# A change to a kernel

A Trainium2 kernel in raw Bass. Each change is traced through the code before it is run; then its result is given, and at the end why.

## The inputs

From the reference program:

~~~python
kernel_name = 'mk_macaron_d2_jaxref_r8_e0b0c8'
~~~

The reference program's inputs, by name, type and shape:

~~~text
L0_attn_x: float32 [4, 512, 128]
L0_attn_wq: float32 [128, 128]
L0_attn_wk: float32 [128, 128]
L0_attn_wv: float32 [128, 128]
L0_attn_out_w: float32 [128, 128]
L0_attn_out_b: float32 [128]
L0_ffn_q_node_w: float32 [15, 128]
L0_ffn_q_node_b: float32 [15]
L0_ffn_q_w1: float32 [16, 128, 64]
L0_ffn_q_b1: float32 [16, 64]
L0_ffn_q_w2: float32 [16, 64, 128]
L0_ffn_q_b2: float32 [16, 128]
L0_ffn_k_node_w: float32 [15, 128]
L0_ffn_k_node_b: float32 [15]
L0_ffn_k_w1: float32 [16, 128, 64]
L0_ffn_k_b1: float32 [16, 64]
L0_ffn_k_w2: float32 [16, 64, 128]
L0_ffn_k_b2: float32 [16, 128]
L0_ffn_v_node_w: float32 [15, 128]
L0_ffn_v_node_b: float32 [15]
L0_ffn_v_w1: float32 [16, 128, 64]
L0_ffn_v_b1: float32 [16, 64]
L0_ffn_v_w2: float32 [16, 64, 128]
L0_ffn_v_b2: float32 [16, 128]
L1_attn_norm_w: float32 [128]
L1_attn_W_in: float32 [128, 512]
L1_attn_conv_w: float32 [256, 4]
L1_attn_conv_b: float32 [256]
L1_attn_W_x: float32 [256, 96]
L1_attn_W_dt: float32 [64, 256]
L1_attn_b_dt: float32 [256]
L1_attn_A_log: float32 [256, 16]
L1_attn_D: float32 [256]
L1_attn_W_out: float32 [256, 128]
L1_ffn_gate_w: float32 [8, 128]
L1_ffn_gate_bias: float32 [8]
L1_ffn_w1: float32 [8, 256, 128]
L1_ffn_w2: float32 [8, 128, 256]
L1_ffn_w3: float32 [8, 256, 128]
L1_ffn_sw1: float32 [256, 128]
L1_ffn_sw2: float32 [128, 256]
L1_ffn_sw3: float32 [256, 128]
~~~

## The kernel

This version passes the check below. Parts that the changes do not touch are left out, as marked.

~~~python
from contextlib import ExitStack
import numpy as np
import concourse.bass as bass
from concourse import mybir
F32 = mybir.dt.float32
F32R = mybir.dt.float32r
BF16 = mybir.dt.bfloat16
ALU = mybir.AluOpType
ACT = mybir.ActivationFunctionType
AX_X = mybir.AxisListType.X
P = 128
T = 512
NT = T // P
BATCHES = 4
PAIRS = BATCHES // 2
LEAVES, LEAF_W, TREES = 16, 64, 3
M1 = LEAVES * LEAF_W // P
STEPS = TREES * M1
EXPERTS, MLPS = 8, 9
MSTEPS = MLPS * 2
HEADS, DH, SLOTS = 16, 8, 6
NSTATE, NHALF = 16, 2
# ... lines 23 to 25 left out
LAYERS = ["ffn", "mha", "ffn", "moe", "mamba", "moe"]
UNITS = [(kind, batch) for kind in LAYERS for batch in range(2)]
COUNT = {kind: sum(1 for u in UNITS if u[0] == kind) for kind in LAYERS}
COUNT["unit"], COUNT["pair"] = len(UNITS), 1
PART_RUNS = [(0, 3, 0), (3, 2, 1), (5, 1, 2)]
QUADS = HEADS // 4
SLOTS_4 = [(0, 0, 4)] + [(qt, h, n) for qt, n in ((1, 2), (2, 1), (3, 1)) for h in range(0, 4, n)]
# ... lines 33 to 35 left out
def heads_plan():
    early, rate = NS1 + 9, 1.6
    jobs = [("slot", n) for n in range(QUADS * NS1)]
    for quad in range(QUADS):
        jobs.insert((quad + 1) * NS1 + quad + 2, ("turn", quad))
    plan = {-1: jobs[:early]}
    for step in range(NS2):
        at = [int(early + rate * (step + n)) for n in range(2)]
        plan[step] = jobs[at[0]:at[1]]
        if step % STEPS_4 == 5 and step > STEPS_4:
            plan[step].append(("rows", step // STEPS_4 - 1))
    plan[NS2] = [("rows", QUADS - 1)]
    return plan
# ... lines 49 to 66 stand in the diff
MAX_ROW = SLOTS * DH
class Signal:
    def __init__(self, sem, kind, per, step=1):
        self.sem, self.kind, self.per, self.step = sem, kind, per, step
        self.made = 0
    def by(self, instruction):
# ... lines 73 to 79 stand in the diff
def program(nc, A, out):
    with ExitStack() as ctx:
        def sb(name, shape, dt=F32, stack=ctx):
            return stack.enter_context(nc.sbuf_tensor(name, shape, dt))
        def sem(name):
            return ctx.enter_context(nc.semaphore(name))
        bank = ctx.enter_context(nc.psum_tensor("bank", [P, 8, T], F32))
# ... lines 87 to 95 left out
        owT = sb("owT", [P, P])
        out_b = sb("out_b", [P, P])
        half = sb("half", [P, NT, EXPERTS])
        euler = sb("euler", [P, NT, EXPERTS])
# ... lines 100 to 105 stand in the diff
        conv_b, b_dt, d_skip = col[:, 13:15], col[:, 15:17], col[:, 17:19]
        amat = sb("amat", [P, NHALF, NSTATE])
        gate_b = sb("gate_b", [P, EXPERTS])
        tri = sb("tri", [P, EXPERTS, EXPERTS])
        ident = sb("ident", [P, P])
# ... lines 111 to 114 left out
        X = sb("X", [P, 2, NT, P])
# ... lines 116 to 129 left out
        cparts = sb("cparts", [P, NT, 96], BF16)
# ... lines 131 to 135 left out
        stage_m8 = sb("stage_m8", [P, 6 * P], F32, s)
# ... lines 137 to 156 left out
        f_vT = sb("f_vT", [P, T], F32, s)
# ... lines 158 to 160 left out
        f_s = sb("f_s", [P, 5, NT], F32, s)
# ... lines 162 to 174 left out
        rope = sb("rope", [P, 2, T], F32, s)
# ... lines 176 to 187 left out
        n_xp = sb("n_xp", [P, NHALF, T + 4], F32, s)
        n_xc = sb("n_xc", [P, NHALF, T], F32, s)
# ... lines 190 to 202 left out
        n_cv = n_cor = n_hc
        n_abs, n_u, n_ln, n_low, n_pos = n_db, n_h, n_da, n_cs, n_dtx
        stack_dram = nc.dram_tensor("stack_dram", [2, 2, P // 2, HEADS // 2, T], BF16, kind="Internal").ap()
        max_dram = nc.dram_tensor("max_dram", [QUADS, 12, T], BF16, kind="Internal").ap()
        signals = []
        def sig(name, kind, per, step=1):
# ... lines 209 to 214 stand in the diff
        pair_done = sem("pair_done")
        low_done = sem("low_done")
        bias_act = sem("bias_act")
        bias_dve = sem("bias_dve")
        amat_done = sem("amat_done")
        unit_done = sem("unit_done")
# ... lines 221 to 231 left out
        t_sc = sig("t_sc", "ffn", 1)
        t_bit = sig("t_bit", "ffn", 1)
        t_cnt = sig("t_cnt", "ffn", TREES)
        t_sel = sig("t_sel", "ffn", TREES)
# ... lines 236 to 241 left out
        f_s1 = sig("f_s1", "ffn", STEPS)
        f_hi = sig("f_hi", "ffn", STEPS)
        f_lo = sig("f_lo", "ffn", STEPS)
        f_s2 = sig("f_s2", "ffn", STEPS)
        f_evh = sig("f_evh", "ffn", TREES)
        f_evl = sig("f_evl", "ffn", 2)
        f_vtr = sig("f_vtr", "ffn", 1)
        f_vok = sig("f_vok", "ffn", 1)
        f_sco = sig("f_sco", "ffn", NT)
        f_max = sig("f_max", "ffn", NT)
        f_prob = sig("f_prob", "ffn", NT)
        f_ptr = sig("f_ptr", "ffn", NT)
# ... lines 254 to 266 left out
        a_proj = sig("a_proj", "mha", 4)
        a_took = sig("a_took", "mha", 4)
        a_vpr = sig("a_vpr", "mha", 1)
        a_rotd = sig("a_rotd", "mha", 2)
        a_prt = sig("a_prt", "mha", 6)
        a_res = sig("a_res", "mha", 4)
        a_fill = sig("a_fill", "mha", 3)
        a_vok = sig("a_vok", "mha", 1)
        a_wr = sig("a_wr", "mha", 12, 16)
        a_ldq = [sig(f"a_ldq_{n}", "mha", 1, 16) for n in range(2)]
        a_ldk = [sig(f"a_ldk_{n}", "mha", 2, 16) for n in range(2)]
        a_rld = sig("a_rld", "pair", 1, 16)
        a_s1 = sig("a_s1", "mha", QUADS * NS1)
        a_m1 = sig("a_m1", "mha", QUADS * NS1)
        a_mpt = sig("a_mpt", "mha", QUADS)
        a_mtr = sig("a_mtr", "mha", QUADS)
        a_mok = sig("a_mok", "mha", QUADS)
        a_mwr = sig("a_mwr", "mha", QUADS, 16)
        a_mld = [sig(f"a_mld_{n}", "mha", 2, 16) for n in range(QUADS)]
        a_s2 = sig("a_s2", "mha", NS2)
        a_e2 = sig("a_e2", "mha", NS2)
        a_pv = sig("a_pv", "mha", 4 * NT)
        a_osb = sig("a_osb", "mha", 4)
        a_otr = sig("a_otr", "mha", 4)
        a_norm = sig("a_norm", "mha", 4)
        a_ctr = sig("a_ctr", "mha", 1)
        a_cok = sig("a_cok", "mha", 1)
        a_out = sig("a_out", "mha", 1)
# ... lines 295 to 301 stand in the diff
        n_bc1 = sig("n_bc1", "mamba", 1)
        n_bcp = sig("n_bcp", "mamba", 1)
        n_mids = sig("n_mids", "mamba", 1)
# ... lines 305 to 320 left out
        n_hcs = sig("n_hcs", "mamba", 2 * NSTATE)
        n_ya = sig("n_ya", "mamba", 2 * NSTATE)
        n_y = sig("n_y", "mamba", 2)
# ... lines 324 to 333 stand in the diff
            return (4, 5, 2, 3)[i % 4] if i < len(HEADS_PLAN[-1]) - 8 else 4 + i % 2
        def flat(ap):
            return ap.rearrange("p a b -> p (a b)")
        numbers = [x.num for x in (unit_done, x_in, x_out, dve_step)] + [x.sem.num for x in signals]
        assert numbers == list(range(unit_done.num, unit_done.num + len(numbers)))
        block = ctx.enter_context(nc.Block())
        NSMALL = 17
        @block.sync
        def _(sp):
            def load(dst, name, signal, part=slice(None)):
                sp.dma_start(dst, A[name][:, part] if name == "mw" else A[name]).then_inc(arrived[signal], 16)
            load(splits[0][2], "fw1", "fw1_in")
            load(stage_b[:], "bias", "bias_in")
            load(splits[1][2], "fw2", "fw2_in")
            small = [(stage_aw, "aw"), (stage_win, "win"), (stage_rw, "rw")] + \
                    [(t[:], name) for t, name in ((owT, "owT"), (wx, "wx"), (wdt, "wdt"), (wout, "wout"), (col, "col"),
                                                  (amat, "a_log"), (gate_b, "gate_b"), (tri, "tri"), (ident, "ident"),
                                                  (out_b, "out_b"), (cbf, "cbf"), (tree, "tree"), (pick, "pick"))]
            assert len(small) + 1 == NSMALL
            for dst, name in small:
                load(dst, name, "small_in")
            load(stage_m8[:], "mw", "small_in", slice(2 * HALF_MW, None))
            sp.wait_ge(low_done, 1)
            load(stage_ma, "mw", "mwa_in", slice(0, HALF_MW))
            sp.wait_ge(low_done, 2)
            load(stage_mb, "mw", "mwb_in", slice(HALF_MW, 2 * HALF_MW))
            for side, name in enumerate(("q_rows", "k_rows")):
                for odd in range(2):
                    sp.dma_start(stack_dram[side, odd, MAX_ROW:], A[name][:, odd]).then_inc(rows_in, 16)
            sp.wait_ge(rows_in, 64)
            with sp.Fori(0, PAIRS) as j:
                for p in range(2):
                    sp.dma_start(X[:, p], A["x"][bass.ds(j * 2 + p, 1)].rearrange("o t p d -> p (o t) d")) \
                        .then_inc(x_in, 16)
# ... lines 368 to 374 stand in the diff
                            if n == 1:
                                sp.wait_ge(a_ldk[0].sem, a_ldk[0].at(k, 1))
                            a_ldq[n].by(sp.dma_start(a_q[:, pairs], stack_dram[0].rearrange("o r h t -> (o r) h t")[:, pairs]))
                        for quad in range(QUADS):
                            sp.wait_ge(a_mok.sem, a_mok.at(k, quad))
                            a_mwr.by(sp.dma_start(max_dram[quad], a_mT))
                            sp.wait_ge(a_mwr.sem, a_mwr.at(k, quad))
                            for odd in range(2):
                                r = 64 * odd + MAX_ROW
                                a_mld[quad].by(sp.dma_start(a_q[r:r + 3, 2 * quad:2 * quad + 2],
                                                      max_dram[quad].rearrange("(c h o) t -> o c h t", c=3, o=2)[odd]))
# ... lines 386 to 392 stand in the diff
                            for slot, n, part in PART_RUNS:
                                for odd in range(2):
                                    src = a_parts[64 * odd:64 * odd + 64]
# ... lines 396 to 402 stand in the diff
                sp.sem_clear(range(numbers[0], numbers[-1] + 1))
                sp.sem_inc(pair_done, 1)
        @block.gpsimd
# ... lines 406 to 412 stand in the diff
                    return
                kind, p = UNITS[u]
                k = kth[u]
# ... lines 416 to 421 left out
                if stage in EXPS and kind == "moe" and UNITS[u - 1][0] == "moe":
# ... lines 423 to 425 left out
            def hand_over(u, i):
                if u + 1 < NU:
                    prologue(u + 1, stage_at(POOL_STAGES, i, UNITS[u + 1][0]))
            with pool.Fori(0, PAIRS) as j:
                prologue(0, "guess")
                for u, (kind, p) in enumerate(UNITS):
                    k = kth[u]
                    if kind == "ffn":
                        prologue(u + 1, "guess")
                    if kind == "moe":
                        for i in range(MSTEPS):
# ... lines 437 to 439 left out
                            hand_over(u, i)
                    if kind == "mha":
# ... lines 442 to 447 left out
                    if kind == "mamba":
                        n_fill.by(nc.gpsimd.memset(n_xp[:, :, 0:3], 0.0))
# ... lines 450 to 468 left out
        def _(act):
            def arrival(signal):
                act.wait_ge(arrived[signal], 16 * (NSMALL if signal == "small_in" else 1))
            def bias_part(first, src):
                bias_rows = biasw[first:P]
                nc.scalar.activation(bias_rows, src[first:P], ACT.Copy).then_inc(bias_act, 1)
# ... lines 475 to 492 left out
            act.drain().then_inc(setup_done, 1)
            act.wait_ge(setup_done, 3)
            def prologue(j, u, stage):
                if u == NU:
                    return
                kind, p = UNITS[u]
                k = kth[u]
                if stage == "high":
# ... lines 501 to 503 left out
                if stage == "exp 0" and kind == "moe" and UNITS[u - 1][0] != "moe":
# ... lines 505 to 507 left out
                if stage in HEAD_PARTS and kind == "mha":
                    side, c = divmod(HEAD_PARTS.index(stage), 3)
                    if c == 0:
                        act.wait_ge(a_rotd.sem, a_rotd.at(k, side))
                    else:
                        act.wait_ge(a_res.sem, a_res.at(k, 2 * side + c - 1))
                    if side == 1 and c == 0:
# ... lines 515 to 527 stand in the diff
                        f_evh.by(act.activation((f_q, f_k)[t][0][:], bank[:, 3 + t, :], ACT.Copy))
                    if i in (21, 23):
                        probs(j, k, (i - 21) // 2)
                    if i == 23:
# ... lines 532 to 537 stand in the diff
                probs(j, k, 3)
                copy_pT(j, k, 3)
            def probs(j, k, qt):
                act.wait_ge(f_max.sem, f_max.at(k, qt))
                if qt >= 2:
                    act.wait_ge(f_ptr.sem, f_ptr.at(k, qt - 2))
                f_prob.by(act.activation(f_p[:, qt % 2, :], bank[:, 5, :], ACT.Exp, bias=f_s[:, 1, qt:qt + 1],
                                         scale=LEAF_SCALE, accum_out=f_s[:, 2, qt:qt + 1]))
            def copy_pT(j, k, qt):
                act.wait_ge(f_ptr.sem, f_ptr.at(k, qt))
                f_pok.by(act.activation(f_pT[:, :, qt * P:(qt + 1) * P],
                                        bank[:, 6, :].rearrange("p (t q) -> p t q", t=NT), ACT.Copy))
            def moe(j, u, k):
                for i in range(MSTEPS + 1):
                    if i < MSTEPS:
# ... lines 553 to 555 left out
                        m_silu.by(act.activation(m_sl[:, i % 2, :], bank[:, i % 2, :], ACT.Silu))
# ... lines 557 to 561 left out
                    hand_over(j, u, i)
                act.wait_ge(m_s2.sem, m_s2.at(k, MSTEPS - 1))
                m_y.by(act.activation(m_yT[:], bank[:, 6, :], ACT.Copy))
            def mha(j, u, k):
# ... lines 566 to 570 left out
                hand_over(j, u, 5)
                max_rows(k, 0)
                for s_ in range(NS2):
# ... lines 574 to 582 left out
                    for job, n in HEADS_PLAN[s_]:
                        if job == "turn":
                            max_rows(k, n)
                    if s_ > HEAD_LAG + 5:
                        hand_over(j, u, s_ - HEAD_LAG)
# ... lines 588 to 590 left out
            def max_rows(k, quad):
# ... lines 592 to 594 left out
                b = job_bank(HEADS_JOBS.index(("turn", quad)))
# ... lines 596 to 601 left out
            def mamba(j, u, k):
                for m in range(2):
                    act.wait_ge(n_in.sem, n_in.at(k, m))
                    n_xps.by(act.activation(n_xp[:, m, 3:3 + T], bank[:, m, :], ACT.Copy))
                for m in range(2):
# ... lines 607 to 614 stand in the diff
                n_bc1.by(act.activation(n_bc[64:96], bank[64:96, 4, :], ACT.Copy))
                for m in range(2):
                    act.wait_ge(n_dtp.sem, n_dtp.at(k, m))
                    n_abss.by(act.activation(n_abs[:, m, :], bank[:, m, :], ACT.Abs, bias=b_dt[:, m:m + 1]))
# ... lines 619 to 621 left out
                n_lns.by(act.activation(n_ln[:], n_u[:], ACT.Ln, bias=1.0))
                act.wait_ge(n_dts.sem, n_dts.at(k, 0))
                for n in range(NSTATE):
# ... lines 625 to 632 left out
                    hand_over(j, u, n)
            def hand_over(j, u, i):
                if u + 1 < NU:
                    prologue(j, u + 1, stage_at(ACT_STAGES, i, UNITS[u + 1][0]))
            with act.Fori(0, PAIRS) as j:
                for stage in ACT_STAGES.values():
                    prologue(j, 0, stage)
                for u, (kind, p) in enumerate(UNITS):
                    {"ffn": ffn, "moe": moe, "mha": mha, "mamba": mamba}[kind](j, u, kth[u])
                    unit_end(act, j, u)
        @block.vector
        def _(dve):
# ... lines 645 to 658 left out
            V.memset(ve, 1.0).then_inc(setup_done, 1)
            dve.wait_ge(setup_done, 3)
            steps = [0]
            def step(j, ins):
                steps[0] += 1
                ins.then_inc(dve_step, 1)
                dve.wait_ge(dve_step, steps[0])
# ... lines 666 to 670 left out
            def stats(j, src):
                for t in range(NT):
                    ins = V.bn_stats(st[:, t, :], src[:, t, :])
                step(j, ins)
                for t in range(NT):
                    ins = V.bn_aggr(mv[:, t, :], st[:, t, :])
                step(j, ins)
            def prologue(j, u, stage):
# ... lines 679 to 687 left out
                if stage == "rows":
# ... lines 689 to 691 left out
                    for t in range(NT):
                        ins = V.tensor_scalar(xn[:, p, t, :], X[:, p, t, :], mv[:, t, 0:1], rstd[:, t:t + 1],
# ... lines 694 to 702 left out
                if stage == "rms" and kind == "mamba":
# ... lines 704 to 706 left out
                    for t in range(NT):
                        ins = V.tensor_scalar(xm[p][:, t, :], xn[:, p, t, :], rstd[:, t:t + 1], None, ALU.mult)
# ... lines 709 to 711 left out
                    g_xl.by(V.scalar_tensor_tensor(xT[1][:, p, :], bank[:, 7, :], norm_w if kind == "mamba" else 1.0,
                                                   xT[0][:, p, :].bitcast(F32), ALU.mult, ALU.subtract))
# ... lines 714 to 726 left out
                if kind == "moe":
# ... lines 728 to 735 left out
                    if stage == "fourth":
                        ranks(j, cmp[p])
                    if stage == "combine":
                        combine(j)
                    if stage == "row":
# ... lines 741 to 744 left out
            def scores(j):
                step(j, V.tensor_reduce(gsum, gexp, AX_X, ALU.add))
                step(j, V.reciprocal(grec, gsum))
                step(j, V.tensor_tensor(gsc, gexp, per_token(grec), ALU.mult))
                step(j, V.tensor_tensor(gbi, gsc, gate_b[:].unsqueeze(1).to_broadcast([P, NT, EXPERTS]), ALU.add))
            def ranks(j, cmp):
                full = [P, NT, EXPERTS, EXPERTS]
                other = gbi.unsqueeze(2).to_broadcast(full)
                own = gbi.unsqueeze(3).to_broadcast(full)
                V.tensor_tensor(cmp[:, 0], other, own, ALU.is_gt)
                step(j, V.tensor_tensor(cmp[:, 1], other, own, ALU.is_equal))
                step(j, V.tensor_tensor(cmp[:, 1], cmp[:, 1], tri[:].unsqueeze(1).to_broadcast(full), ALU.mult))
                step(j, V.tensor_tensor(cmp[:, 0], cmp[:, 0], cmp[:, 1], ALU.add))
                step(j, V.tensor_reduce(grank, cmp[:, 0], AX_X, ALU.add))
            def combine(j):
                step(j, V.scalar_tensor_tensor(gcmb, grank, 1.5, gsc, ALU.is_lt, ALU.mult))
                step(j, V.tensor_copy(cparts[:, :, 0:8], gcmb))
                step(j, V.tensor_tensor(gr1, gcmb, cparts[:, :, 0:8], ALU.subtract))
                step(j, V.tensor_copy(cparts[:, :, 32:40], gr1))
                step(j, V.tensor_tensor(gr2, gr1, cparts[:, :, 32:40], ALU.subtract))
                e_prt.by(V.tensor_copy(cparts[:, :, 64:72], gr2))
            def add_rows(j, p, src, scale=1.0):
                V.scalar_tensor_tensor(flat(X[:, p]), src, scale, flat(X[:, p]), ALU.mult, ALU.add)
            def ffn(j, u, k, p):
                for i in range(STEPS):
# ... lines 770 to 776 stand in the diff
                        f_evl.by(V.tensor_tensor((f_q, f_k)[t][1][:], bank[:, 3 + t, :], (f_q, f_k)[t][0][:].bitcast(F32),
# ... lines 778 to 794 stand in the diff
                f_max.by(V.tensor_scalar(f_s[:, 1, qt:qt + 1], f_s[:, 0, qt:qt + 1], -LEAF_SCALE, None, ALU.mult))
            def moe(j, u, k, p):
                for i in range(MSTEPS):
# ... lines 798 to 802 left out
                    if e < EXPERTS:
                        m_ts.by(V.tensor_tensor(m_t[:, i % 2, :], m_sl[:, i % 2, :], bank[:, 2 + i % 2, :], ALU.mult))
                        dve.wait_ge(m_ts.sem, m_ts.at(k, i))
                        dve.wait_ge(m_cr.sem, m_cr.at(k, e))
                        m_hs.by(V.tensor_tensor(m_h[:, i % 3, :], m_t[:, i % 2, :], bank[:, 4 + e % 2, :], ALU.mult))
                    else:
                        m_hs.by(V.tensor_tensor(m_h[:, i % 3, :], m_sl[:, i % 2, :], bank[:, 2 + i % 2, :], ALU.mult))
                    hand_over(j, u, i)
                dve.wait_ge(m_ytr.sem, m_ytr.at(k, 0))
                add_rows(j, p, bank[:, 0, :], 0.5)
            def mha(j, u, k, p):
                V.tensor_tensor(X[:, p], X[:, p], out_b[:].unsqueeze(1).to_broadcast([P, NT, P]), ALU.add)
                hand_over(j, u, 0)
                hand_over(j, u, 2)
                dve.wait_ge(a_vpr.sem, a_vpr.at(k, 0))
                a_vok.by(V.tensor_copy(a_v[:, :, :, 0:DH], bank[:, 4, :].rearrange("p (t h d) -> p t h d", t=NT, d=DH)))
                for n, (job, which) in enumerate(HEADS_PLAN[-1]):
                    head_job(j, k, job, which)
                    if n == 4:
                        hand_over(j, u, 6)
                for s_ in range(NS2):
                    for job, which in HEADS_PLAN[s_]:
                        head_job(j, k, job, which)
                    if s_ >= HEAD_LAG + 7:
                        hand_over(j, u, s_ - HEAD_LAG)
# ... lines 828 to 830 left out
            def normalise(j, k, g):
# ... lines 832 to 834 left out
                src = bank[:, job_bank(HEADS_JOBS.index(("rows", g))), :].rearrange("p (t c w) -> p t c w", t=NT, c=4)
                step(j, V.reciprocal(a_rec[:], src[:, :, :, DH]))
                a_norm.by(V.tensor_tensor(a_rows[:, :, 32 * g:32 * g + 32].rearrange("p t (c d) -> p t c d", d=DH),
                                          src[:, :, :, 0:DH], a_rec[:].unsqueeze(3).to_broadcast([P, NT, 4, DH]),
                                          ALU.mult))
            def rotate(j, k, p, side, c):
# ... lines 841 to 845 left out
                a_took.by(V.scalar_tensor_tensor((full, other)[c], bank[:, 7, :], HEAD_SCALE if side == 0 else 1.0,
                                                 rope[:, c, :], ALU.mult, ALU.mult))
                if c == 1:
                    dve.wait_ge(a_took.sem, a_took.at(k, 2 * side + 1))
                    a_rotd.by(V.tensor_tensor(full, full, other, ALU.add))
# ... lines 851 to 853 left out
            def head_job(j, k, job, n):
                if job == "rows":
                    normalise(j, k, n)
                if job == "slot":
                    quad, (qt, h0, nh) = n // NS1, SLOTS_4[n % NS1]
                    w = (qt + 1) * P
                    dve.wait_ge(a_s1.sem, a_s1.at(k, n))
                    src = bank[:, job_bank(HEADS_JOBS.index((job, n))), 0:nh * w].rearrange("p (h w) -> p h w", w=w)
                    a_m1.by(V.tensor_reduce(a_mx[:, quad, qt, h0:h0 + nh], src, AX_X, ALU.max, negate=True))
# ... lines 863 to 868 left out
                step(j, V.tensor_copy(a_mp[:, quad, :, 1, :], a_mr[:]))
                step(j, V.tensor_tensor(a_mx[:, quad], a_mr[:], a_mp[:, quad, :, 1, :], ALU.subtract))
                a_mpt.by(V.tensor_copy(a_mp[:, quad, :, 2, :], a_mx[:, quad]))
# ... lines 872 to 887 stand in the diff
                dve.wait_ge(n_mids.sem, n_mids.at(k, 0))
                step(j, V.tensor_tensor(n_r[64:96], n_r[64:96], n_mid[64:96], ALU.subtract))
                n_bcp.by(V.tensor_copy(n_bc[0:32], n_r[64:96]))
                for m in range(2):
                    dve.wait_ge(n_abss.sem, n_abss.at(k, m))
                    ins = V.tensor_scalar(n_pos[:, m, :], bank[:, m, :], b_dt[:, m:m + 1], 0.0, ALU.add, ALU.max)
                n_poss.by(ins)
                dve.wait_ge(n_us.sem, n_us.at(k, 0))
                dve.wait_ge(n_sil.sem, n_sil.at(k, 3))
                step(j, V.tensor_scalar(n_cor[:], n_u[:], 1.0, -1.0, ALU.add, ALU.add))
                step(j, V.tensor_tensor(n_cor[:], n_u[:], n_cor[:], ALU.subtract))
                dve.wait_ge(n_lns.sem, n_lns.at(k, 0))
                step(j, V.tensor_tensor(n_cor[:], n_cor[:], n_ln[:], ALU.add))
# ... lines 901 to 904 left out
                n_dts.by(V.tensor_tensor(n_dt[:], n_cor[:], n_pos[:], ALU.add))
                dve.wait_ge(n_dts.sem, n_dts.at(k, 0))
                dve.wait_ge(n_sil.sem, n_sil.at(k, 3))
                n_dtxs.by(V.tensor_tensor(n_dtx[:], n_dt[:], n_xc[:], ALU.mult))
                dve.wait_ge(n_dtxs.sem, n_dtxs.at(k, 0))
                for n in range(NSTATE):
                    dve.wait_ge(n_br.sem, n_br.at(k, n))
                    for m in range(NHALF):
# ... lines 913 to 915 left out
                        n_dbs.by(V.tensor_tensor(n_db[:, m, :], n_dtx[:, m, :], bank[:, 4 + n % 2, :], ALU.mult))
                    for m in range(NHALF):
# ... lines 918 to 922 left out
                        n_scan.by(V.tensor_tensor_scan(n_h[:, m, :], n_da[:, m, :], n_db[:, m, :], 0.0,
                                                       ALU.mult, ALU.add))
                    hand_over(j, u, n)
# ... lines 926 to 935 left out
            def hand_over(j, u, i):
                if u + 1 < NU:
                    prologue(j, u + 1, stage_at(DVE_STAGES, i, UNITS[u + 1][0]))
# ... lines 939 to 946 left out
        def _(pe):
            mm = nc.tensor.matmul
            pe.wait_ge(setup_done, 3)
# ... lines 950 to 955 left out
            def rows(dst, src, idn):
                for t in range(NT):
                    ins = nc.tensor.transpose(dst(t), src(t), idn)
                return ins
            def back(b, src):
                return rows(lambda t: bank[:, b, t * P:(t + 1) * P], lambda t: src[:, t * P:(t + 1) * P], ident[:])
            def prologue(j, u, stage):
# ... lines 963 to 970 left out
                if kind == "ffn":
                    if stage == "first":
                        pe.wait_ge(g_xl.sem, g_xl.at(u, 0))
                        t_sc.by(product(bank[0:96, 7, :], [rw[0][:, 0:96], rw[1][:, 0:96]], xs(p)))
                    if stage == "second":
                        pe.wait_ge(t_bit.sem, t_bit.at(k, 0))
                        t_cnt.by(mm(bank[:, 7, :], tree[:, 0, :], dbit[:], start=True, stop=True))
                    if stage in ("third", "fourth"):
                        t = ("third", "fourth").index(stage) + 1
                        pe.wait_ge(t_sel.sem, t_sel.at(k, t - 1))
                        t_cnt.by(mm(bank[:, 7, :], tree[:, t, :], dbit[:], start=True, stop=True))
                if kind == "mha" and stage in HEAD_ROTATIONS:
# ... lines 983 to 988 left out
                if kind == "moe":
                    if stage == "first":
                        pe.wait_ge(g_xl.sem, g_xl.at(u, 0))
                        for t in range(NT):
                            x = [xT[c][:, p, t * P:(t + 1) * P] for c in range(2)]
                            ins = product(bank[:, 7, t * EXPERTS:(t + 1) * EXPERTS], x,
                                          [rw[0][:, 96:104], rw[1][:, 96:104]])
                        e_log.by(ins)
                    if stage == "weights":
                        pe.wait_ge(e_prt.sem, e_prt.at(k, 0))
                        tr = bank[0:96, 7, 0:T // 2].bitcast(BF16)
                        e_tr.by(rows(lambda t: tr[:, t * P:(t + 1) * P], lambda t: cparts[:, t, :], identb))
            def ready(j, u):
                kind, p = UNITS[u]
                pe.wait_ge(g_xl.sem, g_xl.at(u, 0))
            def ffn(j, u, k, p):
                x = xs(p)
                ready(j, u)
                pe.wait_ge(t_sel.sem, t_sel.at(k, TREES - 1))
                for i in range(STEPS + 2):
# ... lines 1009 to 1015 stand in the diff
                    if i >= 2:
                        i2 = i - 2
                        t, m = divmod(i2, M1)
                        acc = bank[:, 3 + t % 2, :]
# ... lines 1020 to 1046 stand in the diff
                else:
                    pe.wait_ge(f_prob.sem, f_prob.at(k, qt - 1))
                f_sco.by(product(bank[:, 5, :], [f_q[c][:, qt * P:(qt + 1) * P] for c in range(2)],
                                 [f_k[c][:] for c in range(2)]))
            def turn(j, k, qt):
                pe.wait_ge(f_prob.sem, f_prob.at(k, qt))
                if qt:
                    pe.wait_ge(f_pok.sem, f_pok.at(k, qt - 1))
                f_ptr.by(rows(lambda t: bank[:, 6, t * P:(t + 1) * P],
# ... lines 1056 to 1061 stand in the diff
                f_pv.by(ins)
            def moe(j, u, k, p):
                x = xs(p)
                ready(j, u)
                pe.wait_ge(e_row.sem, e_row.at(k, 0))
                for i in range(MSTEPS + 3):
                    if i < MSTEPS:
# ... lines 1069 to 1073 left out
                        if m == 0 and e < EXPERTS:
                            if e >= 2:
                                pe.wait_ge(m_hs.sem, m_hs.at(k, i - 3))
                            m_cr.by(mm(bank[:, 4 + e % 2, :], pick[:, e:e + 1].to_broadcast([96, P]), R[0:96, p, 0, :],
                                       start=True, stop=True))
                    if i >= 3:
                        i2 = i - 3
                        e, m = divmod(i2, 2)
                        pe.wait_ge(m_lo.sem, m_lo.at(k, i2))
                        m_s2.by(product(bank[:, 6, :], [mw[c][:, e, 4 + m, :] for c in range(2)],
                                        [m_hh[c][:, i2 % 3, :] for c in range(2)], start=i2 == 0, stop=i2 == MSTEPS - 1))
                    hand_over(j, u, i)
# ... lines 1086 to 1088 left out
                m_ytr.by(back(0, m_yT))
            def mha(j, u, k, p):
                x = xs(p)
                ready(j, u)
                for t in range(NT):
                    ins = product(bank[:, 4, t * P:(t + 1) * P], [xT[c][:, p, t * P:(t + 1) * P] for c in range(2)],
                                  [aw[c][:, 4, :] for c in range(2)])
                a_vpr.by(ins)
                hand_over(j, u, 4)
# ... lines 1098 to 1102 left out
                for s_ in range(NS2 + 3):
                    if s_ < NS2:
# ... lines 1105 to 1110 left out
                        for n in range(2):
# ... lines 1112 to 1115 left out
                            ins = mm(bank[:, b, 0:P], identb, mask_kq, start=False, stop=True)
# ... lines 1117 to 1119 left out
                    if s_ >= 3 and s_ % 2 == 1:
# ... lines 1121 to 1125 left out
                        for c in range(4):
                            ring = (2 * q_ + c // 2) % 4
                            ins = mm(bank[32 * c:32 * c + 32, 6, kt * P:T], a_v[:, kt, 4 * g + c, :],
# ... lines 1129 to 1136 left out
                for t in range(NT):
                    ins = mm(bank[:, 2, t * P:(t + 1) * P], a_o[:, t * P:(t + 1) * P], owT[:], start=True, stop=True)
                a_out.by(ins)
# ... lines 1140 to 1142 left out
            def bank_free(k, i):
                if i < len(HEADS_PLAN[-1]) - 8:
                    i -= 2
                if i >= 2:
                    job, n = HEADS_JOBS[i - 2]
                    signal = {"slot": a_m1, "turn": a_mok, "rows": a_norm}[job]
                    pe.wait_ge(signal.sem, signal.at(k, n))
            def head_job(k, job, n):
# ... lines 1151 to 1153 left out
                if job == "slot":
                    quad, (qt, h0, nh) = n // NS1, SLOTS_4[n % NS1]
                    if quad == 2 and n % NS1 == 0:
                        rows_of_half(k, 1)
                    w = (qt + 1) * P
                    for c in range(nh):
                        h = 4 * quad + h0 + c
                        mm(bank[:, b, c * w:(c + 1) * w], a_q[:, h // 2, qt * P:(qt + 1) * P], a_k[:, h, 0:w],
                           start=True, stop=False)
                        ins = mm(bank[:, b, c * w + qt * P:(c + 1) * w], identb, mask_qk, start=False, stop=True)
                    a_s1.by(ins)
                if job == "turn":
                    pe.wait_ge(a_mpt.sem, a_mpt.at(k, n))
                    tr = bank[0:12, b, 0:T // 2].bitcast(BF16)
                    a_mtr.by(rows(lambda t: tr[:, t * P:(t + 1) * P], lambda t: flat(a_mp[:, n, t]), identb))
                if job == "rows":
                    pe.wait_ge(a_osb.sem, a_osb.at(k, n))
                    a_otr.by(back(b, a_o))
            def mamba(j, u, k, p):
                x = xs(p)
# ... lines 1174 to 1179 stand in the diff
                n_xdb.by(ins)
                pe.wait_ge(n_dtc.sem, n_dtc.at(k, 0))
                for m in range(2):
                    n_dtp.by(mm(bank[:, m, :], wdt[:, m, :], n_dtr[:], start=True, stop=True))
# ... lines 1184 to 1187 left out
                for n in range(NSTATE + 2):
                    if n < NSTATE:
                        if n >= 2:
                            pe.wait_ge(n_dbs.sem, n_dbs.at(k, 2 * n - 3))
                        n_br.by(mm(bank[:, 4 + n % 2, :], pick[:, n:n + 1].to_broadcast([96, P]), n_bc[:],
# ... lines 1193 to 1195 left out
                        n_cr.by(mm(bank[:, n % 2, :], pick[:, 16 + n:17 + n].to_broadcast([96, P]), n_bc[:],
                                   start=True, stop=True))
                    if n >= 2:
                        for m in range(2):
# ... lines 1200 to 1210 stand in the diff
                    prologue(j, u + 1, stage_at(PE_STAGES, i, UNITS[u + 1][0]))
            with pe.Fori(0, PAIRS) as j:
                for stage in PE_STAGES.values():
                    prologue(j, 0, stage)
                for u, (kind, p) in enumerate(UNITS):
                    {"ffn": ffn, "moe": moe, "mha": mha, "mamba": mamba}[kind](j, u, kth[u], p)
# ... lines 1217 to 1225 left out
    rope = np.stack([np.concatenate([cos, cos]), np.concatenate([-sin, sin])], 1)
# ... lines 1227 to 1278 left out
def layouts(a):
# ... lines 1280 to 1287 left out
    fw1, fw2, bias = zeros(P, TREES, M1 * P), zeros(P, TREES, M1, P), const["bias"]
# ... lines 1289 to 1319 left out
    for at, name in ((13, "conv_b"), (15, "b_dt"), (17, "D")):
        col[:, at:at + 2] = a[f"L1_attn_{name}"].reshape(NHALF, P).T
    d["gate_b"] = np.broadcast_to(a["L1_ffn_gate_bias"], (P, EXPERTS))
    d.update(fw1=fw1.reshape(P, -1), fw2=fw2.reshape(P, -1), bias=bias, rw=rw, col=col, mw=mw.reshape(P, -1))
# ... lines 1324 to 1340 left out
~~~

## The check

Each version is built for the chip and then run in the instruction-level simulator with its race detector on. The run must end, and the outputs must be finite and agree with the reference within bounds. A version can fail by a data race, a semaphore race, a deadlock, NaN or inf, wrong values, a read of memory that it has not written, or a refusal by the build. The simulator fills memory that was never written with NaN and refuses most reads of bytes that still belong to an earlier tile.

## Change 1, to the kernel above

~~~diff
--- before.py
+++ after.py
@@ -49,18 +49,28 @@
 HEADS_PLAN = heads_plan()
 HEADS_JOBS = [job for step in sorted(HEADS_PLAN) for job in HEADS_PLAN[step]]
 DVE_STAGES = {0: "stats", 2: "rows", 4: "rms", 6: "low", 8: "first", 10: "second", 12: "third", 13: "scores",
-              14: "fourth", 15: "combine", 16: "k first", 17: "row", 18: "k second", 20: "k rest", 22: "k last"}
+              14: "fourth", 15: "combine", 17: "row"}
 POOL_STAGES = {0: "guess", 3: "rms", 8: "exp 0", 9: "exp 1", 10: "exp 2", 11: "exp 3"}
-ACT_STAGES = {5: "high", 8: "exp 0", 11: "q 0", 13: "q 1", 15: "q 2", 19: "k 0", 21: "k 1", 23: "k 2"}
-PE_STAGES = {4: "turn", 7: "first", 9: "second", 11: "third", 13: "fourth", 15: "k first", 16: "k second",
-             17: "weights"}
+ACT_STAGES = {5: "high", 8: "exp 0"}
+PE_STAGES = {4: "turn", 7: "first", 9: "second", 11: "third", 13: "fourth", 16: "weights"}
+HEAD_DVE_STAGES = {0: "stats", 2: "rows", 6: "low", 7: "first", 9: "second", 10: "third", 11: "fourth", 12: "k first",
+                   14: "k second", 15: "k rest", 16: "k last"}
+HEAD_ACT_STAGES = {5: "high", 10: "q 0", 11: "q 1", 12: "q 2", 15: "k 0", 16: "k 1", 17: "k 2"}
+HEAD_PE_STAGES = {4: "turn", 7: "first", 9: "second", 12: "k first", 14: "k second"}
+FFN_LAG = 7
+ATTEND_AT = {0: [("values", 0)], 1: [("score", 2), ("turn", 1)], 3: [("turn", 2), ("score", 3)],
+             5: [("weigh", 0), ("weigh", 1), ("weigh", 2), ("turn", 3)], 7: [("weigh", 3)]}
 EXPS = [f"exp {t}" for t in range(NT)]
 HEAD_PARTS = [f"{side} {c}" for side in "qk" for c in range(3)]
 HEAD_ROTATIONS = ["first", "second", "k first", "k second"]
 HEAD_RESIDUALS = ["third", "fourth", "k rest", "k last"]
-HEAD_LAG = 8
+HEAD_LAG = 12
 def stage_at(table, i, kind):
     late = ("turn", "high", "low")
+    if kind == "mha" and table is not POOL_STAGES:
+        for own, ahead in ((DVE_STAGES, HEAD_DVE_STAGES), (ACT_STAGES, HEAD_ACT_STAGES), (PE_STAGES, HEAD_PE_STAGES)):
+            if table is own:
+                return ahead.get(i)
     if kind == "mamba":
         table = {n + 2 * (name in late): name for n, name in table.items() if name in late + ("stats", "rows", "rms", "guess")}
     return table.get(i)
@@ -73,7 +83,7 @@
         self.made += 1
         instruction.then_inc(self.sem, self.step)
     def at(self, k, i):
-        assert 0 <= i < self.per and 0 <= k < COUNT[self.kind]
+        assert 0 <= k * self.per + i and i < self.per and k < COUNT[self.kind]
         return (k * self.per + i + 1) * self.step
     def whole(self):
         assert self.made == self.per * COUNT[self.kind], (self.made, self.per, self.kind)
@@ -100,6 +110,7 @@
         wx = sb("wx", [P, NHALF, 96])
         wdt = sb("wdt", [64, NHALF, P])
         wout = sb("wout", [P, NHALF, P])
+        taps = sb("taps", [P, 4, P])
         col = sb("col", [P, 20])
         leaf_thr, node_b, norm_w = (col[:, i:i + 1] for i in range(3))
         conv_w = col[:, 5:13].rearrange("p (m c) -> p m c", m=NHALF)
@@ -209,6 +220,7 @@
             signals.append(Signal(sem(name), kind, per, step))
             return signals[-1]
         arrived = {name: sem(name) for name in ("fw1_in", "bias_in", "fw2_in", "small_in", "mwa_in", "mwb_in")}
+        taps_done = sem("taps_done")
         rows_in = sem("rows_in")
         split_done = sem("split_done")
         setup_done = sem("setup_done")
@@ -295,7 +307,8 @@
         n_in = sig("n_in", "mamba", 4)
         n_fill = sig("n_fill", "mamba", 1)
         n_xps = sig("n_xps", "mamba", 2)
-        n_cvs = sig("n_cvs", "mamba", 2)
+        n_cvs = sig("n_cvs", "mamba", 1)
+        n_cvp = sig("n_cvp", "mamba", 1)
         n_sil = sig("n_sil", "mamba", 4)
         n_xdb = sig("n_xdb", "mamba", 1)
         n_dtc = sig("n_dtc", "mamba", 1)
@@ -324,10 +337,16 @@
         n_o = sig("n_o", "mamba", 1)
         kth = [sum(1 for v in UNITS[:u] if v[0] == UNITS[u][0]) for u in range(len(UNITS))]
         NU = len(UNITS)
+        def runs_on(u):
+            return UNITS[u] == ("ffn", 0)
+        def done_before(u):
+            return 4 * sum(not runs_on(v) for v in range(u))
         def unit_end(eng, j, u):
+            if runs_on(u):
+                return
             eng.drain().then_inc(unit_done, 1)
             if u < NU - 1:
-                eng.wait_ge(unit_done, 4 * (u + 1))
+                eng.wait_ge(unit_done, done_before(u + 1))
             else:
                 eng.wait_ge(pair_done, j + 1)
         def job_bank(i):
@@ -368,7 +387,7 @@
                 for u, (kind, p) in enumerate(UNITS):
                     k = kth[u]
                     if kind == "mha":
-                        sp.wait_ge(unit_done, 4 * u)
+                        sp.wait_ge(unit_done, done_before(u))
                         sp.wait_ge(a_wr.sem, a_wr.at(k, 11))
                         for n in range(2):
                             pairs = slice(4 * n, 4 * n + 4)
@@ -386,7 +405,7 @@
                     if u + 1 < NU and UNITS[u + 1][0] == "mha":
                         k = kth[u + 1]
                         if k == 0:
-                            sp.wait_ge(unit_done, 4 * u)
+                            sp.wait_ge(unit_done, done_before(u))
                             a_rld.by(sp.dma_start(rope[:], A["rope"]))
                         for side in range(2):
                             sp.wait_ge(a_prt.sem, a_prt.at(k, 3 * side + 2))
@@ -396,7 +415,7 @@
                                     src = src[:, part:part + 1].to_broadcast([64, n, T]) if side == 0 else src[:, 0:n]
                                     dst = stack_dram[side, odd, DH * slot:DH * (slot + n)]
                                     a_wr.by(sp.dma_start(dst.rearrange("(c d) h t -> (d h) c t", c=n), src))
-                sp.wait_ge(unit_done, 4 * NU)
+                sp.wait_ge(unit_done, done_before(NU))
                 for p in range(2):
                     sp.dma_start(out[bass.ds(j * 2 + p, 1)].rearrange("o t p d -> p (o t) d"), X[:, p]).then_inc(x_out, 16)
                 sp.wait_ge(x_out, 32)
@@ -406,7 +425,13 @@
         def _(pool):
             pool.memset(half[:], -0.5)
             pool.memset(euler[:], float(np.exp(np.float32(1.0))))
-            pool.memset(cparts[:], 0.0).then_inc(setup_done, 1)
+            pool.memset(cparts[:], 0.0)
+            pool.wait_ge(arrived["small_in"], 16 * NSMALL)
+            for c in range(4):
+                nc.gpsimd.tensor_scalar(taps[:, c, :], ident[:], conv_w[:, 1, c:c + 1], None, ALU.mult) \
+                    .then_inc(taps_done, 1)
+                pool.wait_ge(taps_done, c + 1)
+            pool.drain().then_inc(setup_done, 1)
             pool.wait_ge(setup_done, 3)
             def prologue(u, stage):
                 if u == NU:
@@ -515,13 +540,20 @@
                         act.wait_ge(a_wr.sem, a_wr.at(k, 5))
                     a_prt.by(act.activation(a_parts[:, c, :], a_rot(p)[0], ACT.Copy))
             def ffn(j, u, k):
+                p = UNITS[u][1]
                 for i in range(STEPS + 1):
                     if i < STEPS:
                         act.wait_ge(f_s1.sem, f_s1.at(k, i))
-                        if i >= 4:
+                        if i >= 4 or p == 1:
                             act.wait_ge(f_s2.sem, f_s2.at(k, i - 4))
                         f_hi.by(act.activation(f_h[0][:, i % 4, :], bank[:, i % 3, :], ACT.Relu))
-                    hand_over(j, u, i)
+                    hand_over(j, u, i - FFN_LAG * p)
+                    if p == 1:
+                        if i in (2, 4):
+                            copy_pT(j, k - 1, i // 2)
+                            probs(j, k - 1, i // 2 + 1)
+                        if i == 6:
+                            copy_pT(j, k - 1, 3)
                     if i in (11, 19):
                         t = (11, 19).index(i)
                         act.wait_ge(f_s2.sem, f_s2.at(k, M1 * t + M1 - 1))
@@ -532,6 +564,8 @@
                         copy_pT(j, k, 0)
                 act.wait_ge(f_s2.sem, f_s2.at(k, STEPS - 1))
                 f_evh.by(act.activation(f_vT[:], bank[:, 3, :], ACT.Copy))
+                if p == 0:
+                    return
                 copy_pT(j, k, 1)
                 probs(j, k, 2)
                 copy_pT(j, k, 2)
@@ -607,8 +641,12 @@
                     act.wait_ge(n_in.sem, n_in.at(k, 2 + m))
                     n_sil.by(act.activation(n_sz[:, m, :], bank[:, 2 + m, :], ACT.Silu))
                 for m in range(2):
-                    act.wait_ge(n_cvs.sem, n_cvs.at(k, m))
-                    n_sil.by(act.activation(n_xc[:, m, :], n_cv[:, m, :], ACT.Silu))
+                    if m == 0:
+                        act.wait_ge(n_cvs.sem, n_cvs.at(k, 0))
+                        n_sil.by(act.activation(n_xc[:, m, :], n_cv[:, m, :], ACT.Silu))
+                    else:
+                        act.wait_ge(n_cvp.sem, n_cvp.at(k, 0))
+                        n_sil.by(act.activation(n_xc[:, m, :], bank[:, 5, :], ACT.Silu, bias=conv_b[:, 1:2]))
                 act.activation(lnv, half[:, 0, 0:NT], ACT.Exp)
                 act.wait_ge(n_xdb.sem, n_xdb.at(k, 0))
                 n_dtc.by(act.activation(n_dtr[:], bank[0:64, 4, :], ACT.Copy))
@@ -770,7 +808,14 @@
                     dve.wait_ge(f_hi.sem, f_hi.at(k, i))
                     f_lo.by(V.scalar_tensor_tensor(f_h[1][:, i % 4, :], bank[:, i % 3, :], 0.0,
                                                    f_h[0][:, i % 4, :].bitcast(F32), ALU.max, ALU.subtract))
-                    hand_over(j, u, i)
+                    if p == 1:
+                        if i == 0:
+                            rows_of_v(k - 1)
+                        if i in (1, 3):
+                            score_max(j, k - 1, 2 + i // 2)
+                        if i == 7:
+                            weighted(j, k - 1, 0)
+                    hand_over(j, u, i - FFN_LAG * p)
                     if i in (11, 19):
                         t = (11, 19).index(i)
                         dve.wait_ge(f_evh.sem, f_evh.at(k, t))
@@ -778,17 +823,25 @@
                                                  ALU.subtract))
                     if i in (20, 22):
                         score_max(j, k, (i - 20) // 2)
+                if p == 0:
+                    return
+                hand_over(j, u, STEPS - FFN_LAG)
+                rows_of_v(k)
+                score_max(j, k, 2)
+                score_max(j, k, 3)
+                weighted(j, k, p)
+            def rows_of_v(k):
                 dve.wait_ge(f_vtr.sem, f_vtr.at(k, 0))
                 f_vok.by(V.tensor_copy(f_v[:], bank[:, 3, :].rearrange("p (t d) -> p t d", t=NT)))
-                score_max(j, k, 2)
-                score_max(j, k, 3)
+            def weighted(j, k, p):
                 dve.wait_ge(f_prob.sem, f_prob.at(k, 3))
                 step(j, V.reciprocal(f_s[:, 3, :], f_s[:, 2, :]))
                 step(j, V.tensor_scalar(f_s[:, 4, :], f_s[:, 3, :], 0.5, None, ALU.mult))
                 dve.wait_ge(f_pv.sem, f_pv.at(k, NT - 1))
                 for qt in range(NT):
-                    V.scalar_tensor_tensor(X[:, p, qt, :], bank[:, 4, qt * P:(qt + 1) * P], f_s[:, 4, qt:qt + 1],
-                                           X[:, p, qt, :], ALU.mult, ALU.add)
+                    ins = V.scalar_tensor_tensor(X[:, p, qt, :], bank[:, 4, qt * P:(qt + 1) * P], f_s[:, 4, qt:qt + 1],
+                                                 X[:, p, qt, :], ALU.mult, ALU.add)
+                step(j, ins)
             def score_max(j, k, qt):
                 dve.wait_ge(f_sco.sem, f_sco.at(k, qt))
                 step(j, V.tensor_reduce(f_s[:, 0, qt:qt + 1], bank[:, 5, :], AX_X, ALU.max))
@@ -872,16 +925,15 @@
             def mamba(j, u, k, p):
                 V.tensor_tensor(X[:, p], X[:, p], xn[:, p], ALU.add)
                 dve.wait_ge(n_fill.sem, n_fill.at(k, 0))
-                for m in range(2):
-                    dve.wait_ge(n_xps.sem, n_xps.at(k, m))
-                    step(j, V.tensor_scalar(n_cv[:, m, :], n_xp[:, m, 0:T], conv_w[:, m, 0:1], conv_b[:, m:m + 1],
-                                            ALU.mult, ALU.add))
-                    for c in range(1, 4):
-                        ins = V.scalar_tensor_tensor(n_cv[:, m, :], n_xp[:, m, c:c + T], conv_w[:, m, c:c + 1],
-                                                     n_cv[:, m, :], ALU.mult, ALU.add)
-                        if c < 3:
-                            step(j, ins)
-                    n_cvs.by(ins)
+                dve.wait_ge(n_xps.sem, n_xps.at(k, 0))
+                step(j, V.tensor_scalar(n_cv[:, 0, :], n_xp[:, 0, 0:T], conv_w[:, 0, 0:1], conv_b[:, 0:1],
+                                        ALU.mult, ALU.add))
+                for c in range(1, 4):
+                    ins = V.scalar_tensor_tensor(n_cv[:, 0, :], n_xp[:, 0, c:c + T], conv_w[:, 0, c:c + 1],
+                                                 n_cv[:, 0, :], ALU.mult, ALU.add)
+                    if c < 3:
+                        step(j, ins)
+                n_cvs.by(ins)
                 dve.wait_ge(n_bc1.sem, n_bc1.at(k, 0))
                 step(j, V.tensor_tensor(n_r[64:96], bank[64:96, 4, :], n_bc[64:96], ALU.subtract))
                 n_mids.by(V.tensor_copy(n_mid[64:96], n_r[64:96]))
@@ -1009,7 +1061,7 @@
                     if i < STEPS:
                         t, m = divmod(i, M1)
                         b = bank[:, i % 3, :]
-                        if i >= 3:
+                        if i >= 3 or p == 1:
                             pe.wait_ge(f_lo.sem, f_lo.at(k, i - 3))
                         product(b, [fw1[c][:, t, m * P:(m + 1) * P] for c in range(2)], x, stop=False)
                         f_s1.by(mm(b, b1w[:, t, m * P:(m + 1) * P], R[:, p, t, :], start=False, stop=True))
@@ -1020,27 +1072,28 @@
                         pe.wait_ge(f_lo.sem, f_lo.at(k, i2))
                         if i2 == 2 * M1:
                             pe.wait_ge(f_evl.sem, f_evl.at(k, 0))
+                        if i2 == 0 and p == 1:
+                            pe.wait_ge(f_vok.sem, f_vok.at(k - 1, 0))
                         if m == 0:
                             mm(acc, b2w[:, t, :], R[:, p, t, :], start=True, stop=False)
                         f_s2.by(product(acc, [fw2[c][:, t, m, :] for c in range(2)],
                                         [f_h[c][:, i2 % 4, :] for c in range(2)], start=False, stop=m == M1 - 1))
-                    hand_over(j, u, i)
+                    if p == 1 and i < FFN_LAG + 1:
+                        attend(j, k - 1, ATTEND_AT.get(i, ()))
+                    hand_over(j, u, i - FFN_LAG * p)
                     if i in (21, 23):
                         score(j, k, (i - 21) // 2)
                     if i == 24:
                         turn(j, k, 0)
-                pe.wait_ge(f_evh.sem, f_evh.at(k, 2))
-                f_vtr.by(back(3, f_vT))
-                score(j, k, 2)
-                turn(j, k, 1)
-                turn(j, k, 2)
-                score(j, k, 3)
-                pe.wait_ge(f_vok.sem, f_vok.at(k, 0))
-                weigh(j, k, 0)
-                weigh(j, k, 1)
-                weigh(j, k, 2)
-                turn(j, k, 3)
-                weigh(j, k, 3)
+                if p == 1:
+                    attend(j, k, [item for at in sorted(ATTEND_AT) for item in ATTEND_AT[at]])
+            def attend(j, k, items):
+                for what, qt in items:
+                    if what == "values":
+                        pe.wait_ge(f_evh.sem, f_evh.at(k, 2))
+                        f_vtr.by(back(3, f_vT))
+                    else:
+                        {"score": score, "turn": turn, "weigh": weigh}[what](j, k, qt)
             def score(j, k, qt):
                 if qt == 0:
                     pe.wait_ge(f_evl.sem, f_evl.at(k, 1))
@@ -1056,6 +1109,7 @@
                               lambda t: f_p[:, qt % 2, t * P:(t + 1) * P], ident[:]))
             def weigh(j, k, qt):
                 pe.wait_ge(f_pok.sem, f_pok.at(k, qt))
+                pe.wait_ge(f_vok.sem, f_vok.at(k, 0))
                 for kt in range(NT):
                     ins = mm(bank[:, 4, qt * P:(qt + 1) * P], f_pT[:, kt, qt * P:(qt + 1) * P], f_v[:, kt, :],
                              start=kt == 0, stop=kt == NT - 1)
@@ -1174,6 +1228,11 @@
                 ready(j, u)
                 for n in range(4):
                     n_in.by(product(bank[:, n, :], [win[c][:, n, :] for c in range(2)], x))
+                pe.wait_ge(n_xps.sem, n_xps.at(k, 1))
+                pe.wait_ge(n_fill.sem, n_fill.at(k, 0))
+                for c in range(4):
+                    ins = mm(bank[:, 5, :], taps[:, c, :], n_xp[:, 1, c:c + T], start=c == 0, stop=c == 3)
+                n_cvp.by(ins)
                 for m in range(2):
                     pe.wait_ge(n_sil.sem, n_sil.at(k, 2 + m))
                     ins = mm(bank[0:96, 4, :], wx[:, m, :], n_xc[:, m, :], start=m == 0, stop=m == 1)
@@ -1200,11 +1259,11 @@
                             pe.wait_ge(n_hcs.sem, n_hcs.at(k, 2 * n - 4 + m))
                             n_ya.by(mm(bank[:, 2 + m, :], ident[:], n_hc[:, m, :], start=n == 2, stop=n == NSTATE + 1))
                     hand_over(j, u, n)
-                for m in range(2):
-                    pe.wait_ge(n_y.sem, n_y.at(k, m))
-                    for t in range(NT):
+                pe.wait_ge(n_y.sem, n_y.at(k, 1))
+                for t in range(NT):
+                    for m in range(2):
                         ins = mm(bank[:, 6, t * P:(t + 1) * P], n_db[:, m, t * P:(t + 1) * P], wout[:, m, :],
-                                 start=m == 0 and t == 0, stop=m == 1 and t == NT - 1)
+                                 start=m == 0, stop=m == 1)
                 n_o.by(ins)
             def hand_over(j, u, i):
                 if u + 1 < NU:
~~~

### Trace

1. The hunks in order.
- Stage tables: DVE, ACT and PE tables are shortened, "weights" moves 17→16, `HEAD_*_STAGES`, `FFN_LAG = 7` and `ATTEND_AT` are added, and `HEAD_LAG` goes 8→12.
- `at` accepts a negative i when k > 0.
- `taps` is new (2 KiB per partition), with `taps_done`. `n_cvs` drops to 1 and `n_cvp` is added.
- `runs_on`, `done_before`, `unit_end`: units 0 and 4 lose their barrier. SP waits are rescaled, the rope load among them.
- Pool builds `taps` before `setup_done`.
- ACT, DVE, PE `ffn`: the attention tail of batch 0 moves into the loop of batch 1 (banks 3 to 6; f_q, f_k, f_v, f_p, f_pT, f_s).
- Mamba: the second conv half moves to PE bank 5, and the output product is reordered in bank 6.

2. Barrier counts. Units are ffn0, ffn1, mha0, mha1, ffn0, ffn1, moe0, moe1, mamba0, mamba1, moe0, moe1. `done_before(2)` = 4, `(3)` = 8, `(4)` = 12, `(6)` = 16, `(11)` = 36, `(12)` = 40. Ten units with four drains each give 40. SP waits for 4 before loading `a_q` for unit 2, which is the end of unit 1. The counts agree.

3. Rings across the lost barrier. M1 = 8 and STEPS = 24; 24 % 3 = 0 and 24 % 4 = 0, so slots line up. PE at i=0 of unit 1 waits `f_lo.at(1, -3)` = 22, the last reader of bank 0 (step 21). ACT at i=0 waits `f_s2.at(1, -4)` = 21, the last reader of f_h slot 0 (step 20). DVE's f_h[1] write follows `f_hi`. `at` allows it: 24 - 4 ≥ 0. Closed.

4. Could the interleave deadlock? Unit 1:
- i=0: PE "values" waits `f_evh(k-1,2)`, which ACT issues before its return. DVE's f_lo(0) then `rows_of_v` gives f_vok.
- i=1: PE score 2 needs f_prob 1 (ACT i=23 of unit 0), and turn 1 needs f_pok 0. DVE takes max 2.
- i=2: PE waits f_vok and f_lo(0), both issued. ACT does pT 1, then probs 2 on f_max 2.
- i=3: PE turn 2 and score 3 need f_prob 2 and f_pok 1. DVE takes max 3.
- i=4: ACT does pT 2 and probs 3. PE i=4 needs only f_lo(2).
- i=5: PE weigh 0, 1, 2, then turn 3. i=6: ACT pT 3.
- i=7: PE weigh 3 needs f_pok 3. DVE f_lo(7), then `weighted` on f_pv(3).

No wait points forward. `i < FFN_LAG + 1` includes 7, and the last trips are plain.

5. Banks. Bank 3: the first accumulator of unit 1 waits `f_vok.at(k - 1, 0)` at i2=0. Bank 4: t=1 opens at i2=8 on f_lo(8), which DVE issues after `weighted`, whose final `step(j, ins)` waits for completion. Bank 5: score(k,0) at i=21 follows f_lo(19), which follows ACT's probs 3 at i=4. Bank 6: turn(k,0) at i=24 follows f_lo(22), past ACT's copy at i=6. None overlaps.

6. SBUF of the old attention. f_q is rewritten at ACT i=11 after `f_s2(k,7)`, issued by PE at i=9, past score 3 at i=3; the Trainium skill states that matmuls complete in program order. f_p slot 0 is rewritten at i=21, after ACT has seen f_ptr 3. f_s row 2 is rewritten only after f_max(k,0), after DVE's reciprocal. f_v and f_vT are rewritten at the end. X[:, 0] is read by stats of unit 2 at i - 7 = 0, after `weighted` at i == 7. Closed.

7. Stages of mha in an ffn loop with lag 7. DVE "first" at i=14 needs PE stage 7, at PE i=14, which needs f_lo(12) and DVE's low at i=13. ACT "q 0" (10) needs DVE "second" (9); DVE "third" (10) needs "q 0"; "q 1" (11) needs "third"; "fourth" (11) needs "q 1". PE "k first" (12) and "k second" (14) follow DVE takes 9 and 12. ACT reaches 24 - 7 = 17 for "k 2", and DVE 16 for "k last". For moe, DVE combine is at i=22 and PE weights at i=23. DVE's score_max 1 at i=22 comes after its own combine, so no cycle; row is called with `STEPS - FFN_LAG` = 17. The negative indices give `None`.

8. In mha the DVE calls cover 0, 2, 6 and then 7 onward from step 19. The expressions for NS2 and PE's calls are left out. If NS2 is 32, as four quads of eight steps suggest, index 17 falls at step 29 and fits.

9. `taps`. Are ident and col present? Both are in `small`, and Pool waits `16 * NSMALL`; `pool.drain()` then signals setup, which PE waits for. The operands are SBUF, legal for GpSimd. Matmul c gives w[p,c]·n_xp[p,c+t], the same sum as before. Columns run to 515; 0:3 come from n_fill and 3:515 from n_xps, and both are waited for. The bias comes through ACT from `conv_b[:, 1:2]`.

10. Bank 5 in mamba: the writer comes before `n_cvp`, ACT reads, and PE waits `n_sil.at(k, 3)` before any n_br into bank 5. n_cv aliases n_hc, and DVE's n_cor write waits n_sil 3. Half 1 of n_cv is not read. n_cvs 1 and n_cvp 1 match two units. Closed.

11. Bank 6 output: `start=m == 0` for every t. The Trainium skill says that the start flag clears bits over the whole bank, not data. With m inner, each column group is finished before the next start, so nothing is lost. The wait on n_y(1) covers n_y(0) if both come from one in-order engine; those lines are left out.

12. Rope. `sp.wait_ge(unit_done, done_before(u))` with u=1 is now a wait for 0, where it was 4. Who could still use those bytes? For j=1, SP has already waited for all units and x_out. Rope is read in unit 1 while ffn runs, so it must lie apart from the ffn scratch. For j=0 the old wait also covered setup; now SP has only seen low_done 2 and rows_in 64, and the splits of `stage_mb` and `stage_m8` may be open. Whether rope, in a scratch stack `s`, overlays a staging buffer depends on lines left out. This stays open.

13. Semaphore numbering: taps_done stands before unit_done, and n_cvp is a `sig`, so the contiguous assert holds. The SBUF total cannot be formed; growth is 2 KiB.

14. Weighing. Everything visible closes. The riskiest new access in the printed code is PE's t=1 accumulator into bank 4 while DVE reads the old attention there, closed by `step(j, ins)` in `weighted` before f_lo(8). The only remaining doubt is the rope DMA against setup staging, a possible data race that the printed lines do not establish. The forecast is a pass with that reservation.

Verdict before the run: it passes the check (chance of passing: 69 in 100).

### Result

The version failed with a data race.

~~~text
RaceCondition: Single-core race (core 0)
WRITE(rope) without proper synchronization with prior op READ(stage_m8) which is DVE instruction #8, but this WRITE is only synchronized with DVE instructions through #3. The current op is SDMA packets on HWDGE queue of SP (qSPDynamicHW) engines 0,1,2,3,4,5,6,7,8,9,10,11,12,13,14,15 (#28 on engine 0).
Prior Instruction I-2141 : DVE TensorTensor wait:S[split_done]>=6 out=[dt.float32r@mw_l_set+6144:[[6912, 128], [1, 768]]] in=[dt.float32@stage_m8_set:[[768, 128], [1, 768]], dt.float32@mw_h_set+6144:[[6912, 128], [1, 768]]] op=AluOpType.subtract  update:S[low_done]++1
Current Instruction I-101 :  SP DMACopy wait:S[unit_done]>=0 out=[dt.float32@rope_set:[[1024, 128], [1, 1024]]] in=[dt.float32@in_rope_dram_set:[[1024, 128], [1, 1024]]] queue=qSPDynamicHW mode=Copy oob_is_err=True cce_op=AluOpType.bypass single_packet=False ant_dge_precooked=True  update:S[a_rld]+=16
~~~

## Trying a fix

Step 12 found it: `done_before(1)` is 0, so I-101 writes `rope` synchronized with DVE only through #3, while DVE #8, I-2141, reads `stage_m8`. The load needs an edge behind setup; `setup_done` at 3 gives it without restoring unit 0's barrier.

~~~diff
--- before.py
+++ after.py
@@ -406,5 +406,5 @@
                         k = kth[u + 1]
                         if k == 0:
-                            sp.wait_ge(unit_done, done_before(u))
+                            sp.wait_ge(setup_done, 3)
                             a_rld.by(sp.dma_start(rope[:], A["rope"]))
                         for side in range(2):
~~~

DVE's `setup_done` increment sits on its last printed setup instruction, likely after every split, and ACT and Pool increment after a drain, so the load follows the staging reads. None of the three waits for the rope load, and `setup_done` lies outside the cleared range, so no deadlock appears and the second pair passes at once. The risk is a hidden second fault in the ffn interleave or in the left-out lines; a pass is more likely. Chance of passing: 77 in 100.

The patched version passed the check.

The pass confirms that `sp.wait_ge(setup_done, 3)` supplies the missing order. The patch cures the fault; it was not run on a chip. It gives up only the rope load's overlap with the rest of setup and leaves units 0 and 4 without their barrier. That DVE's increment follows every split was a guess at left-out lines. The other hunks passed together and are not proven singly.

## Why change 1 failed

A wait orders only what its count stands for, and `unit_done` at 0 or more is true from the start. Before the change the threshold was `4 * u` = 4: each of the four compute engines had drained after unit 0, and so had passed its own `wait_ge(setup_done, 3)`. That protected the staging reads. On a chip nothing would hold the DMA back either: the Trainium skill's overview calls unsynchronized access to the same memory a real hazard.

The trace in hindsight. The forecast was wrong at its weighing, not for want of visiting the place. Step 12 found the line, the value 0, the missing cover of setup and `stage_m8`, then left it open. Step 14 then said "Everything visible closes" and named the bank 4 access the riskiest, although that access has a wait and the rope load had lost its own.

The printed code gave enough to rank it first, though not to prove that the bytes are shared. `rope` and `stage_m8` are both allocated with a stack argument `s`, unlike `owT` or `X`, which suggests reusable scratch. SP also holds back the loads of `stage_ma` and `stage_mb` until `low_done`, a sign that staging space is reused. The old wait of 4 was the only printed order between the rope load and the split of `stage_m8`. A wait whose threshold becomes 0 is a removed wait, so a pass rested on showing that nothing it ordered still needed an order.

Step 2 says "The counts agree" after listing thresholds from 4 to 40, yet does not evaluate `done_before(1)`, the one that degenerates.

To carry over. When a barrier is dropped and wait thresholds are recomputed, evaluate every threshold; for one that becomes 0, or that now stands for an earlier point, list what the old wait ordered, setup reads of shared scratch included, and find another order for each pair of accesses that can touch the same bytes.
